# A change to a kernel

A Trainium2 kernel in Tile for eight cores. Each change is traced through the code before it is run; then its result is given, and at the end why.

## The inputs

From the reference program:

~~~python
kernel_name = 'mk_macaron_d1_jaxref_r4_f7536b'
~~~

The reference program's inputs, by name, type and shape, before any split over the cores:

~~~text
L0_attn_x: bfloat16 [4, 1024, 256]
L0_attn_in_proj_w: bfloat16 [2176, 256]
L0_attn_conv_w: bfloat16 [1024, 1, 4]
L0_attn_conv_b: bfloat16 [1024]
L0_attn_A_param: bfloat16 [16, 64, 64]
L0_attn_ln_w: bfloat16 [1024]
L0_attn_ln_b: bfloat16 [1024]
L0_attn_out_proj_w: bfloat16 [256, 1024]
L0_ffn_router_weight: bfloat16 [16, 256]
L0_ffn_e_bias: bfloat16 [16]
L0_ffn_gate_w: bfloat16 [16, 128, 256]
L0_ffn_up_w: bfloat16 [16, 128, 256]
L0_ffn_down_w: bfloat16 [16, 256, 128]
L0_ffn_sh_gate_w: bfloat16 [256, 256]
L0_ffn_sh_up_w: bfloat16 [256, 256]
L0_ffn_sh_down_w: bfloat16 [256, 256]
~~~

## The kernel

This version passes the check below. Parts that the changes do not touch are left out, as marked.

~~~python
import contextlib
from itertools import chain
import concourse.bass as bass
import concourse.tile as tile
from concourse import mybir
from concourse.masks import make_identity
from concourse.replica_groups import get_cc_xor_peer_info
BF = mybir.dt.bfloat16
F32 = mybir.dt.float32
ALU = mybir.AluOpType
ACTF = mybir.ActivationFunctionType
AX = mybir.AxisListType
E = mybir.EngineType
ALL = [list(range(8))]
NE = 16
def run(gen, n=None):
    k = 0
    while n is None or k < n:
        try:
            next(gen)
        except StopIteration:
            return
        k += 1
class Side:
    def __init__(self, *gens):
        self.q = [[0.0, g] for g in gens]
        self.pe = self.vec = 0.0
    def step(self, c):
        start = max(c[0], self.vec)
        try:
            w = next(c[1])
        except StopIteration:
            self.q.remove(c)
            return
        self.vec = start + 0.12
        c[0] = start + 0.2 * (w if isinstance(w, (int, float)) else 1)
    def go(self, pe=None, vec=0.0):
        if pe is None:
            while self.q:
                self.step(min(self.q, key=lambda c: c[0]))
            return
        self.pe += pe
        self.vec += vec
        while self.q:
            c = min(self.q, key=lambda c: c[0])
            if max(c[0], self.vec) > self.pe:
                break
            self.step(c)
        self.pe = max(self.pe, self.vec - 1.5)
        self.vec = max(self.vec, self.pe - 1.5)
    def until(self, ready):
        while not ready() and self.q:
            self.step(min(self.q, key=lambda c: c[0]))
    def add(self, gen):
        self.q.append([max(self.vec, self.pe), gen])
def input_shard_spec():
    eight = (("core_a", "core_b", "hbm"), None, None)
    return {
        "L0_attn_x": (("core_a", "core_b"), "hbm", None),
        "L0_ffn_gate_w": eight,
        "L0_ffn_up_w": eight,
        "L0_ffn_down_w": eight,
    }
class K:
    def __init__(self, tc, ins, outs):
        self.tc, self.nc, self.ins, self.out = tc, tc.nc, ins, outs[0]
    def psum(self, tag, shape, dt=F32):
        return self.pp[tag].tile(shape, dt, name=tag, tag=tag)
    def constants(self):
        nc, cp = self.nc, self.cp
        self.nhalf = cp.tile([128, 4], F32, name="nhalf")
        nc.gpsimd.memset(self.nhalf[:], -0.5)
        self.ident = cp.tile([128, 128], BF, name="ident")
        make_identity(nc, self.ident[:])
    def constants2(self):
        nc, cp = self.nc, self.cp
        self.gthr = cp.tile([128, 2, 4, 4], F32, name="gthr")
# ... lines 78 to 81 left out
        for h in range(2):
            sco = cp.tile([128, 2, 20], F32, name=f"sco{h}")
            nc.gpsimd.memset(sco[:, :, 16:20], 2.5e-21)
            mk = cp.tile([128, 2, 20], F32, name=f"mk{h}")
            nc.gpsimd.memset(mk[:, :, 16:20], -1e30)
            tv = cp.tile([128, 2, 3, 4], F32, name=f"tv{h}")
            nc.gpsimd.memset(tv[:, :, 2, :], -1e30)
            self.rt.append((sco, mk, tv))
    def constants3(self):
        nc, cp = self.nc, self.cp
        self.tri = cp.tile([128, 128], BF, name="tri")
        nc.gpsimd.memset(self.tri[:], 1.0)
        nc.gpsimd.affine_select(out=self.tri[:], in_=self.tri[:], pattern=[[1, 128]], compare_op=ALU.is_ge,
                                fill=0.0, base=0, channel_multiplier=-1)
    def ln_half(self, x, h, xnT, off, xlT=None, light=False, done=None):
        nc, wp = self.nc, self.wp
        st = wp.tile([128, 2, 6], F32, name="st")
        mv = wp.tile([128, 2, 2], F32, name="mv")
        for k in range(2):
            nc.vector.bn_stats(st[:, k, :], x[:, 2 * h + k, :])
            yield
        for k in range(2):
            nc.vector.bn_aggr(mv[:, k, :], st[:, k, :])
        rs = wp.tile([128, 2], F32, name="rs")
        self.rstd(mv[:, :, 1], rs[:], 2)
        yield 6
        xn = wp.tile([128, 2, 256], BF, name="xn")
        for k in range(2):
            nc.vector.tensor_scalar(xn[:, k, :], x[:, 2 * h + k, :], mv[:, k, 0:1], rs[:, k : k + 1],
                                    op0=ALU.subtract, op1=ALU.mult)
        if xlT is not None:
            nb = wp.tile([128, 2], F32, name="nb")
            nc.vector.scalar_tensor_tensor(nb[:], mv[:, :, 0], -1.0, rs[:], op0=ALU.mult, op1=ALU.mult)
            xl = wp.tile([128, 2, 256], BF, name="xl")
            xf = wp.tile([128, 2, 256], F32, name="xf")
            for k in range(2):
                nc.scalar.activation(xf[:, k, :], x[:, 2 * h + k, :], ACTF.Identity, scale=rs[:, k : k + 1], bias=nb[:, k : k + 1])
        yield 4
        ps = self.psum("tp", [128, 2, 256], BF)
        for k in range(2):
            for a in range(2):
                nc.tensor.transpose(ps[:, a, k * 128 : (k + 1) * 128], xn[:, k, a * 128 : (a + 1) * 128], self.ident[:])
        yield 2
        nc.scalar.copy(xnT[:, :, off + h * 256 : off + h * 256 + 256], ps[:])
        if xlT is not None:
            (nc.gpsimd if light else nc.vector).tensor_tensor(xl[:, 0, :], xf[:, 0, :], xn[:, 0, :], op=ALU.subtract)
            nc.gpsimd.tensor_tensor(xl[:, 1, :], xf[:, 1, :], xn[:, 1, :], op=ALU.subtract)
            yield 5
            ps = self.psum("tp", [128, 2, 256], BF)
            for k in range(2):
                for a in range(2):
                    nc.tensor.transpose(ps[:, a, k * 128 : (k + 1) * 128], xl[:, k, a * 128 : (a + 1) * 128], self.ident[:])
            yield 2
            (nc.scalar.copy if light else nc.vector.tensor_copy)(xlT[:], ps[:])
        if done is not None:
            done.append(True)
        yield 2
    def rstd(self, var_ap, out, n):
        nc = self.nc
        nc.vector.tensor_scalar(out, var_ap, 1e-5, None, op0=ALU.add)
        nc.gpsimd.tensor_tensor(out, out, self.nhalf[:, 0:n], op=ALU.pow)
    def route(self, h, xh, xl, res):
        nc, wp = self.nc, self.wp
        ps = self.psum("tp", [128, 2, 16], F32)
        for i in range(2):
            t = slice(i * 128, (i + 1) * 128)
            for k, (src, a) in enumerate(((xh, 0), (xh, 1), (xl, 0), (xl, 1))):
                nc.tensor.matmul(ps[:, i, :], lhsT=src[:, a, t], rhs=self.rwT[:, a, :], start=(k == 0), stop=(k == 3))
        yield 2
        th = wp.tile([128, 2, 16], F32, name="th")
        nc.scalar.activation(th[:], ps[:], ACTF.Tanh, scale=0.5)
        yield 2
        sc = wp.tile([128, 2, 16], F32, name="sc")
# ... lines 155 to 157 left out
        mx = wp.tile([128, 16], F32, name="mx")
        pr = wp.tile([128, 16], F32, name="pr")
# ... lines 160 to 165 left out
        gs = wp.tile([128, 8], F32, name="gs")
        g2 = wp.tile([128, 8], F32, name="g2")
# ... lines 168 to 177 left out
        df = wp.tile([128, 2, 4, 4], F32, name="df")
# ... lines 179 to 183 left out
        cnt = wp.tile([128, 2, 4], F32, name="cnt")
        nc.vector.tensor_reduce(cnt[:], df[:], axis=AX.X, op=ALU.add)
        yield
        mr = wp.tile([128, 2, 20], F32, name="mr")
        ws = wp.tile([128, 2, 20], F32, name="ws")
        sm = wp.tile([128, 2], F32, name="sm")
        wb = wp.tile([128, 2, 16], BF, name="wb")
# ... lines 191 to 215 left out
        wT = wp.tile([16, 256], BF, name="wT")
        nc.vector.tensor_copy(wT[:], pt[:])
        yield
        wB = wp.tile([128, 16, 256], BF, name="wB")
        wd = self.dp.tile([16, 256], BF, name="wd")
        nc.sync.dma_start(out=wd[:, :], in_=wT[:])
        for e in range(0, 16, 4):
            nc.sync.dma_start(out=wB[:, e : e + 4, :].rearrange("p e t -> p (e t)"),
                              in_=wd[e : e + 4, :].rearrange("e t -> (e t)").unsqueeze(0).to_broadcast([128, 1024]))
        res.append(wB)
        yield
    def load_weights(self, x0, xv):
        nc, ins, cp, sp = self.nc, self.ins, self.cp, self.stage
        ipw = ins["L0_attn_in_proj_w"]
        self.own = [sp.tile([128, 6, 128], BF, name=f"own{e}") for e in range(2)]
        self.sh_nat = sp.tile([128, 2, 4, 128], BF, name="sh_nat")
        self.shd = sp.tile([128, 2, 256], BF, name="shd")
        self.rw_nat = sp.tile([16, 256], BF, name="rw_nat")
        self.eb = cp.tile([128, 16], BF, name="eb")
        self.ap_nat = cp.tile([64, 1], BF, name="ap_nat")
        def own(e):
            nc.sync.dma_start(out=self.own[e][:, 0:2, :], in_=ins["L0_ffn_gate_w"][e, :, :].rearrange("i (a h) -> i a h", a=2))
            nc.sync.dma_start(out=self.own[e][:, 2:4, :], in_=ins["L0_ffn_up_w"][e, :, :].rearrange("i (a h) -> i a h", a=2))
            nc.sync.dma_start(out=self.own[e][:, 4:6, :], in_=ins["L0_ffn_down_w"][e, :, :].rearrange("(b p) i -> p b i", p=128))
# ... lines 240 to 250 left out
        self.ip_own = sp.tile([128, 2, 256], BF, name="ip_own")
        for w in range(2):
            nc.sync.dma_start(out=self.ip_own[:, w, :], in_=ipw[w * 1024 : (w + 1) * 1024, :].rearrange("(p j) h -> p j h", j=8)[:, bass.ds(pid, 1), :])
        self.ip16 = sp.tile([128, 256], BF, name="ip16")
        nc.sync.dma_start(out=self.ip16[:], in_=ipw[2048:2176, :])
        self.cw = cp.tile([128, 8, 4], BF, name="cw")
        nc.sync.dma_start(out=self.cw[:], in_=ins["L0_attn_conv_w"][:, :, :].rearrange("(p j) o k -> p j (o k)", j=8))
        self.cdiag = cp.tile([128, 8, 4, 128], BF, name="cdiag")
        self.cb = cp.tile([128, 8], BF, name="cb")
        nc.sync.dma_start(out=self.cb[:], in_=ins["L0_attn_conv_b"][:].rearrange("(p j) -> p j", j=8))
        self.lnw8 = cp.tile([128, 8], BF, name="lnw8")
        nc.sync.dma_start(out=self.lnw8[:], in_=ins["L0_attn_ln_w"][:].rearrange("(p j) -> p j", j=8))
        self.lnb8 = cp.tile([128, 8], BF, name="lnb8")
        nc.sync.dma_start(out=self.lnb8[:], in_=ins["L0_attn_ln_b"][:].rearrange("(p j) -> p j", j=8))
        self.ow_nat = cp.tile([128, 2, 1024], BF, name="ow_nat")
        nc.sync.dma_start(out=self.ow_nat[:], in_=ins["L0_attn_out_proj_w"][:, :].rearrange("(j p) c -> p j c", p=128))
        self.apw = cp.tile([128, 512], BF, name="apw")
        nc.sync.dma_start(out=self.apw[:], in_=ins["L0_attn_A_param"][:, :, :].rearrange("a b n -> (a b) n").rearrange("(p j) n -> p (j n)", j=8))
        self.ap0 = sp.tile([128, 64], BF, name="ap0")
        nc.sync.dma_start(out=self.ap0[:], in_=ins["L0_attn_A_param"][0, 0:1, :].to_broadcast([128, 64]))
        self.wall = [cp.tile([128, 8, 768], BF, name=f"wall{e}") for e in range(2)]
        self.ipT = cp.tile([128, 8, 512], BF, name="ipT")
        self.ipT16 = cp.tile([128, 2, 128], BF, name="ipT16")
        self.wsh = cp.tile([128, 2, 768], BF, name="wsh")
        self.mine = [sp.tile([128, 768], BF, name=f"mine{e}") for e in range(2)]
        self.mine_ip = sp.tile([128, 512], BF, name="mine_ip")
        self.rwT = cp.tile([128, 2, 16], BF, name="rwT")
    def expert(self, q):
        if q == 8:
            return [self.wsh[:, j, :] for j in range(2)]
        return [self.wall[q // 4][:, 2 * (q % 4) + j, :] for j in range(2)]
    def six(self, blocks):
        ps = self.psum("tp", [128, 6, 128], BF)
        for k in range(6):
            self.nc.tensor.transpose(ps[:, k, :], blocks[k], self.ident[:])
        return ps[:].rearrange("p k f -> p (k f)")
    def prep_own(self, e):
        nc = self.nc
        ps = self.six([self.own[e][:, k, :] for k in range(6)])
        nc.vector.tensor_copy(self.mine[e][:, 0:448], ps[:, 0:448])
        nc.scalar.copy(self.mine[e][:, 448:768], ps[:, 448:768])
        self.cw1.remote_dma_broadcast_einops(self.wall[e][:], self.mine[e][:], remote_sem=self.cw1.sems[e], repeat="R p f -> S p R f")
    def prep_ip(self):
        nc = self.nc
        ps = self.psum("tp", [128, 6, 128], BF)
# ... lines 296 to 300 left out
        yield
        nc.scalar.copy(self.mine_ip[:], ps[:, 0:4, :].rearrange("p k f -> p (k f)"))
        nc.vector.tensor_copy(self.ipT16[:], ps[:, 4:6, :])
        self.cw1.remote_dma_broadcast_einops(self.ipT[:], self.mine_ip[:], remote_sem=self.cw1.sems[2], repeat="R p f -> S p R f")
        yield
    def take(self, e):
        dst = self.ipT if e == 2 else self.wall[e]
        self.cw1.wait_inc(self.cw1.sems[e], 16, acquire=[dst[:]])
    def prep_router(self):
        nc = self.nc
        self.ebh = self.cp.tile([128, 2, 16], F32, name="ebh")
        nc.vector.tensor_scalar(self.ebh[:], self.eb[:].unsqueeze(1).to_broadcast([128, 2, 16]), 0.5, None, op0=ALU.add)
        ps = self.psum("tp", [128, 2, 16], BF)
        for a in range(2):
            nc.tensor.transpose(ps[:, a, :], self.rw_nat[:, a * 128 : (a + 1) * 128], self.ident[0:16, 0:16])
        nc.vector.tensor_copy(self.rwT[:], ps[:])
    def prep_shared(self):
        nc = self.nc
        yield 22
        for j in range(2):
            ps = self.six([self.sh_nat[:, j, k, :] for k in range(4)] + [self.shd[:, b, j * 128 : (j + 1) * 128] for b in range(2)])
            yield
            nc.vector.tensor_copy(self.wsh[:, j, 0:512], ps[:, 0:512])
            nc.scalar.mul(self.wsh[:, j, 512:768], ps[:, 512:768], 0.5)
            yield 2
        self.shared_ready = True
    def prep_pool(self):
        nc, cp, sp = self.nc, self.cp, self.stage
        self.cbf = cp.tile([128, 8], F32, name="cbf")
        self.owT = cp.tile([128, 8, 258], BF, name="owT")
        self.lnwf = cp.tile([128, 8], F32, name="lnwf")
        nc.gpsimd.memset(self.owT[:, :, 256:258], 1.0)
        nc.gpsimd.tensor_copy(self.cbf[:], self.cb[:])
        nc.gpsimd.tensor_copy(self.lnwf[:], self.lnw8[:])
    def prep_taps(self, js):
        nc = self.nc
        for j in js:
            nc.gpsimd.tensor_tensor(self.cdiag[:, j, :, :], self.ident[:].unsqueeze(1).to_broadcast([128, 4, 128]),
                                    self.cw[:, j, :].unsqueeze(2).to_broadcast([128, 4, 128]), op=ALU.mult)
    def prep_ssm(self):
        nc, cp, sp = self.nc, self.cp, self.stage
        self.bterm = cp.tile([128, 256], F32, name="bterm")
        owr = cp.tile([128, 8, 256], BF, name="owr")
        Sb = cp.tile([128, 256], F32, name="Sb")
        for q in range(4):
            ps = self.psum("tp", [128, 2, 256], BF)
            for jj in range(2):
                j = q * 2 + jj
                for o in range(2):
                    nc.tensor.transpose(ps[:, jj, o * 128 : (o + 1) * 128],
                                        self.ow_nat[:, o, :].rearrange("p (c j) -> p j c", j=8)[:, j, :], self.ident[:])
            yield 2
            nc.scalar.copy(owr[:, q * 2 : q * 2 + 2, :], ps[:])
            yield 3
        ps = self.psum("tp", [128, 2, 256], F32)
        for w, src in ((0, self.lnw8), (1, self.lnb8)):
            for j in range(8):
                nc.tensor.matmul(ps[:, w, :], lhsT=src[:, j : j + 1].to_broadcast([128, 128]), rhs=owr[:, j, :],
                                 start=(j == 0), stop=(j == 7))
            yield 4
        nc.scalar.activation(Sb[:], ps[:, 0, :], ACTF.Copy, scale=1.0 / 1024)
        nc.scalar.copy(self.bterm[:], ps[:, 1, :])
        yield
        for j in range(8):
            nc.vector.scalar_tensor_tensor(self.owT[:, j, 0:256], owr[:, j, :], self.lnwf[:, j : j + 1], Sb[:], op0=ALU.mult, op1=ALU.subtract)
            yield 2
    def power_exponents(self):
        nc, sp = self.nc, self.stage
        self.io = sp.tile([64, 1024], F32, name="io")
        nc.gpsimd.iota(self.io[:, 0:512], pattern=[[1, 512]], base=1, channel_multiplier=0, allow_small_or_imprecise_dtypes=True)
        nc.gpsimd.iota(self.io[:, 512:1024], pattern=[[-1, 512]], base=511, channel_multiplier=0, allow_small_or_imprecise_dtypes=True)
        self.iom = sp.tile([64, 256], F32, name="iom")
        nc.gpsimd.iota(self.iom[:, 0:128], pattern=[[-1, 128]], base=64, channel_multiplier=0, allow_small_or_imprecise_dtypes=True)
        nc.gpsimd.iota(self.iom[:, 128:256], pattern=[[1, 128]], base=-64, channel_multiplier=0, allow_small_or_imprecise_dtypes=True)
    def prep_powers(self):
        nc, cp = self.nc, self.cp
        a = cp.tile([64, 1], F32, name="a_dec")
        na = cp.tile([64, 1], F32, name="na_dec")
        ac = cp.tile([64, 1], F32, name="ac")
        nc.vector.tensor_scalar(ac[:], self.ap_nat[:], 0.225, None, op0=ALU.min)
        nc.scalar.activation(a[:], ac[:], ACTF.Exp)
        nc.scalar.mul(na[:], a[:], -1.0)
        self.pw = cp.tile([64, 1024], F32, name="pw")
        self.pm = cp.tile([64, 256], F32, name="pm")
        nc.scalar.activation(self.pm[:], self.iom[:], ACTF.Exp, scale=na[:])
        yield
        nc.scalar.activation(self.pw[:], self.io[:], ACTF.Exp, scale=na[:])
    def ffn(self, xh, ready, wres, res, lag, share=False, last=False, order=None):
        nc, hp = self.nc, self.hp
        if not ready:
            self.side.until(lambda: ready)
        acc = None if last else self.psum("acc", [128, 2, 256])
        res.append(acc)
        gate, val, hs = {}, {}, {}
        def up(q):
            if q == 8 and not self.shared_ready:
                self.side.until(lambda: self.shared_ready)
            g = self.psum("gu", [128, 2, 256])
            u = self.psum("gu", [128, 2, 256])
            wt = self.expert(q)
            for o, dst in ((0, g), (256, u)):
                for j in range(2):
                    for a in range(2):
                        nc.tensor.matmul(dst[:, j, :], lhsT=wt[j][:, o + a * 128 : o + a * 128 + 128], rhs=xh[:, a, :], start=(a == 0), stop=(a == 1))
            sg = hp.tile([128, 2, 256], BF, name="sg")
            nc.scalar.activation(sg[:], g[:], ACTF.Silu)
            gate[q], val[q] = sg, u
        def mult(q):
            h = hp.tile([128, 2, 256], BF, name="h", tag="h", bufs=18)
            nc.vector.tensor_tensor(h[:], gate.pop(q)[:], val.pop(q)[:], op=ALU.mult)
            hs[q] = h
        def weigh(q):
            if q < 8:
                self.side.until(lambda: wres)
                (nc.gpsimd if share and q % 2 else nc.vector).tensor_tensor(hs[q][:], hs[q][:], wres[0][:, 2 * q : 2 * q + 2, :], op=ALU.mult)
        def down(q, n, tiles=(0, 1)):
            h = hs[q]
            wt = self.expert(q)
            for j in range(2):
                for i in tiles:
                    nc.tensor.matmul(acc[:, i, :], lhsT=h[:, j, i * 128 : (i + 1) * 128], rhs=wt[j][:, 512:768],
                                     start=(n == 0 and i == 0 and j == 0), stop=(n == 8 and j == 1), skip_group_check=True)
        order = order or [8] + list(range(8))
        for n in range(9 + lag):
            if n < 9:
                up(order[n])
                yield n, 1.05, 0.0
            if 1 <= n <= 9:
                mult(order[n - 1])
                yield n, 0.0, 0.6
            if n >= lag and not last:
                down(order[n - lag], n - lag)
            if lag - 1 <= n < 8 + lag:
                weigh(order[n - lag + 1])
            yield n, 0.53 if n >= lag else 0.0, 0.33 if n >= lag - 1 else 0.0
        if last:
            acc = [self.psum("acc", [128, 256]) for _ in range(2)]
            res[0] = acc
            for i in range(2):
                for n in range(9):
                    for j in range(2):
                        nc.tensor.matmul(acc[i][:], lhsT=hs[order[n]][:, j, i * 128 : (i + 1) * 128], rhs=self.expert(order[n])[j][:, 512:768],
                                         start=(n == 0 and j == 0), stop=(n == 8 and j == 1))
                yield 100 + i, 1.0, 0.0
    def decay_flag(self):
        nc, cp, sp = self.nc, self.cp, self.stage
        E = mybir.EngineType
        ne = sp.tile([128, 8, 64], F32, name="ne")
        big = sp.tile([128, 65], BF, name="big")
        fl = sp.tile([128, 1], BF, name="fl")
        one = sp.tile([128, 1], BF, name="one")
        fi = cp.tile([1, 1], mybir.dt.int32, name="fi")
        apv = self.apw[:].rearrange("p (j n) -> p j n", j=8)
        nc.gpsimd.memset(one[:], 1.0)
        nc.gpsimd.tensor_tensor(ne[:], apv, self.ap0[:].unsqueeze(1).to_broadcast([128, 8, 64]), op=ALU.subtract)
        nc.gpsimd.tensor_tensor(ne[:], ne[:], ne[:], op=ALU.mult)
        nv = ne[:].rearrange("p j n -> p (j n)")
        for w in (256, 128, 64, 32, 16, 8, 4, 2, 1):
            nc.gpsimd.tensor_tensor(nv[:, 0:w], nv[:, 0:w], nv[:, w : 2 * w], op=ALU.add)
        yield
        nc.vector.tensor_scalar(big[:, 0:64], self.ap0[:], 0.22, None, op0=ALU.is_gt)
        nc.vector.tensor_scalar(big[:, 64:65], nv[:, 0:1], 0.0, None, op0=ALU.not_equal)
        yield
        nc.vector.tensor_reduce(fl[:], big[:], axis=AX.X, op=ALU.max)
        yield 6
        ps = self.psum("tp", [1, 1], F32)
        nc.tensor.matmul(ps[:], lhsT=fl[:], rhs=one[:], start=True, stop=True)
        yield 2
        nc.vector.tensor_copy(fi[:], ps[:])
        yield 4
        self.flag = nc.values_load(fi[0:1, 0:1], engines=[E.Pool, E.SP], min_val=0, max_val=128)
        yield
    def scan_setup(self):
        flat = lambda t: t[:].rearrange("p a b -> p (a b)")
        jn = lambda ap: ap.rearrange("p (j n) -> p j n", j=8)
        nt = lambda ap: ap.rearrange("p (n t) -> p n t", n=64)
        f = flat(self.ow_nat).bitcast(F32)
        self.sA, self.sS = jn(f[:, 0:512]), jn(f[:, 512:1024])
        self.sM = self.yg[:, :, 256:384].bitcast(F32)
        self.sE = jn(flat(self.x0).bitcast(F32)[:, 0:512])
        self.sF = jn(flat(self.lo0))
        self.sB, self.sC = nt(flat(self.xc)[:, 0:4096]), nt(self.cdiag[:].rearrange("p j k c -> p (j k c)"))
        self.bcd = self.dp.tile([64, 1024], BF, name="bcd", tag="bcd", bufs=1)
        self.std = self.dp.tile([64, 1024], BF, name="std", tag="std", bufs=1)
    def scan_step(self, t):
        nc = self.nc
        nc.gpsimd.tensor_tensor(self.sM, self.sx[:, :, t : t + 1].to_broadcast([128, 8, 64]),
                                self.sB[:, :, t % 64].unsqueeze(1).to_broadcast([128, 8, 64]), op=ALU.mult)
        nc.gpsimd.tensor_tensor(self.sS, self.sS, self.sA, op=ALU.mult)
        nc.gpsimd.tensor_tensor(self.sS, self.sS, self.sM, op=ALU.add)
    def scan_load(self, dst, w, t):
        self.nc.sync.dma_start(out=dst, in_=self.bcd[:, 512 * w + t : 512 * w + t + 64].unsqueeze(0).to_broadcast([128, 64, 64]))
    def scan_state(self):
        nc = self.nc
        nc.sync.dma_start(out=self.bcd[:, :], in_=self.bcr[0:64, :, :].rearrange("n w t -> n (w t)"))
        nc.gpsimd.memset(self.sM, 2.718281828459045)
        nc.gpsimd.tensor_scalar(self.sE, self.apw[:].rearrange("p (j n) -> p j n", j=8), 5.0, None, op0=ALU.min)
        nc.gpsimd.tensor_tensor(self.sA, self.sM, self.sE, op=ALU.pow)
        nc.gpsimd.tensor_scalar(self.sE, self.sA, -1.0, None, op0=ALU.mult)
        nc.gpsimd.tensor_tensor(self.sA, self.sM, self.sE, op=ALU.pow)
        nc.gpsimd.memset(self.sS, 0.0)
        for t in range(512):
            if t % 64 == 0:
                self.scan_load(self.sB, 0, t)
            self.scan_step(t)
        nc.gpsimd.tensor_copy(self.sF, self.sS)
        nc.sync.dma_start(out=self.std[:, :].rearrange("n (a f) -> (n a) f", a=2), in_=self.sF.rearrange("p j n -> p (j n)"))
        nc.sync.dma_start(out=self.st_out[:], in_=self.std[:, :])
    def scan_outputs(self):
        nc = self.nc
        nc.sync.dma_start(out=self.std[:, :], in_=self.st_in[:])
        nc.sync.dma_start(out=self.sF.rearrange("p j n -> p (j n)"), in_=self.std[:, :].rearrange("n (a f) -> (n a) f", a=2))
        nc.gpsimd.tensor_copy(self.sS, self.sF)
        for t in range(512):
            if t % 64 == 0:
                self.scan_load(self.sB, 0, t)
                self.scan_load(self.sC, 1, t)
            self.scan_step(t)
            nc.gpsimd.tensor_tensor(self.sM, self.sS, self.sC[:, :, t % 64].unsqueeze(1).to_broadcast([128, 8, 64]), op=ALU.mult)
            for w in (32, 16, 8, 4, 2, 1):
                nc.gpsimd.tensor_tensor(self.sM[:, :, 0:w], self.sM[:, :, 0:w], self.sM[:, :, w : 2 * w], op=ALU.add)
            dst = self.yg if t < 256 else self.sz
            nc.gpsimd.tensor_tensor(dst[:, :, t : t + 1], self.sz[:, :, t : t + 1], self.sM[:, :, 0:1], op=ALU.mult)
        nc.gpsimd.tensor_tensor(self.y2[:, :, 0:256], self.yg[:, :, 0:256], self.yg[:, :, 0:256], op=ALU.mult)
        nc.gpsimd.memset(self.Cx[:], 0.0)
        nc.gpsimd.memset(self.sxT[:], 1.0)
        nc.gpsimd.memset(self.G[:], 0.0)
        nc.gpsimd.memset(self.G[0:1, 0, :], 1.0)
    def ssm_tiles(self):
        lt = self.late
        self.xc = lt.tile([128, 8, 516], BF, name="xc")
        self.sx = lt.tile([128, 8, 512], BF, name="sx")
        self.sxT = lt.tile([128, 4, 8, 128], BF, name="sxT")
        self.sz = lt.tile([128, 8, 512], BF, name="sz")
        self.bcr = self.xnT
        self.Bmid = lt.tile([64, 4, 128], BF, name="Bmid")
        self.Bend = lt.tile([64, 4, 128], BF, name="Bend")
        self.Bw = lt.tile([64, 512], BF, name="Bw")
        self.Cmid = lt.tile([64, 4, 128], BF, name="Cmid")
        self.Cx = lt.tile([64, 4, 4, 128], BF, name="Cx")
        self.BwT = lt.tile([128, 4, 64], BF, name="BwT")
        self.st_out = lt.tile([64, 1024], BF, name="st_out")
        self.G = lt.tile([128, 4, 512], BF, name="G")
        self.yg = lt.tile([128, 8, 512], BF, name="yg")
        self.y2 = self.xc
    def proj_x(self, xnT, h):
        nc = self.nc
        t = slice(4 + 256 * h, 260 + 256 * h)
        for q in range(4):
            p = self.psum("gu", [128, 2, 256])
            for j in range(2):
                for a in range(2):
                    nc.tensor.matmul(p[:, j, :], lhsT=self.ipT[:, 2 * q + j, a * 128 : a * 128 + 128], rhs=xnT[:, a, t], start=(a == 0), stop=(a == 1))
            if h == 0 and q % 2:
                nc.vector.tensor_copy(self.xc[:, 2 * q : 2 * q + 2, t], p[:])
            else:
                nc.scalar.copy(self.xc[:, 2 * q : 2 * q + 2, t], p[:])
            yield
    def proj_z(self, xnT, h):
        nc = self.nc
        t = slice(4 + 256 * h, 260 + 256 * h)
        for q in range(4):
            p = self.psum("gu", [128, 2, 256])
            for j in range(2):
                for a in range(2):
                    nc.tensor.matmul(p[:, j, :], lhsT=self.ipT[:, 2 * q + j, 256 + a * 128 : 384 + a * 128], rhs=xnT[:, a, t], start=(a == 0), stop=(a == 1))
            nc.scalar.activation(self.sz[:, 2 * q : 2 * q + 2, 256 * h : 256 * h + 256], p[:], ACTF.Silu)
            yield
    def proj_bc(self, xnT, h):
        nc = self.nc
        t = slice(4 + 256 * h, 260 + 256 * h)
        p = self.psum("gu", [64, 2, 256])
        for w in range(2):
            for a in range(2):
                nc.tensor.matmul(p[:, w, :], lhsT=self.ipT16[:, a, 64 * w : 64 * w + 64], rhs=xnT[:, a, t], start=(a == 0), stop=(a == 1))
        yield
        nc.scalar.copy(self.bcr[0:64, :, 256 * h : 256 * h + 256], p[:])
        bv = p[:, 0, :].rearrange("n (i t) -> n i t", i=2)
        cv = p[:, 1, :].rearrange("n (i t) -> n i t", i=2)
        i2 = slice(2 * h, 2 * h + 2)
        bc = lambda ap: ap.unsqueeze(1).to_broadcast([64, 2, 128])
        nc.vector.tensor_tensor(self.Bw[:, 256 * h : 256 * h + 256], p[:, 0, :], self.pw[:, 512 + 256 * h : 768 + 256 * h], op=ALU.mult)
        yield
        nc.vector.tensor_tensor(self.Bmid[:, i2, :], bv, bc(self.pm[:, 0:128]), op=ALU.mult)
        yield
        nc.vector.tensor_tensor(self.Bend[:, i2, :], bv, bc(self.pw[:, 896:1024]), op=ALU.mult)
        yield
        nc.vector.tensor_tensor(self.Cmid[:, i2, :], cv, bc(self.pm[:, 128:256]), op=ALU.mult)
        yield
        for d in range(2 * h + 2):
            lo = max(d, 2 * h)
            n = 2 * h + 2 - lo
            nc.vector.tensor_tensor(self.Cx[:, d, lo : lo + n, :], cv[:, lo - 2 * h : 2, :],
                                    self.pw[:, d * 128 : (d + 1) * 128].unsqueeze(1).to_broadcast([64, n, 128]), op=ALU.mult)
            yield
    def conv(self, xnT):
        nc = self.nc
        ph = self.psum("tp", [128, 8, 4], F32)
        for j in range(8):
            for a in range(2):
                nc.tensor.matmul(ph[:, j, :], lhsT=self.ipT[:, j, a * 128 : a * 128 + 128], rhs=xnT[:, a, 0:4], start=(a == 0), stop=(a == 1))
        nc.vector.tensor_copy(self.xc[:, :, 0:4], ph[:])
        def back(q):
            pt = self.psum("tp", [128, 4, 2, 128], BF)
            for i in range(4):
                for j in range(2):
                    nc.tensor.transpose(pt[:, i, j, :], self.sx[:, 2 * q + j, i * 128 : (i + 1) * 128], self.ident[:])
            nc.vector.tensor_copy(self.sxT[:, :, 2 * q : 2 * q + 2, :], pt[:])
        for j in range(8):
            p = self.psum("gu", [128, 512])
            for k in range(4):
                nc.tensor.matmul(p[:], lhsT=self.cdiag[:, j, k, :], rhs=self.xc[:, j, 1 + k : 513 + k], start=(k == 0), stop=(k == 3))
            nc.scalar.activation(self.sx[:, j, :], p[:], ACTF.Silu, bias=self.cbf[:, j : j + 1])
            if j >= 3 and j % 2:
                back((j - 3) // 2)
            yield
        pt = self.psum("tp", [128, 4, 64], BF)
        for i in range(4):
            nc.tensor.transpose(pt[:, i, :], self.Bw[:, i * 128 : (i + 1) * 128], self.ident[0:64, 0:64])
        nc.vector.tensor_copy(self.BwT[:], pt[:])
        back(3)
    def state(self):
        nc = self.nc
        for q in range(2):
            ps = self.psum("acc", [64, 512])
            for i in range(4):
                nc.tensor.matmul(ps[:], lhsT=self.BwT[:, i, :], rhs=self.sxT[:, i, q * 4 : q * 4 + 4, :].rearrange("p j c -> p (j c)"),
                                 start=(i == 0), stop=(i == 3))
            nc.vector.tensor_copy(self.st_out[:, q * 512 : (q + 1) * 512], ps[:])
    def gmat(self):
        nc, G = self.nc, self.G
        for j in range(4):
            pg = self.psum("gu", [128, 512])
            o = j * 128
            nc.tensor.matmul(pg[0:64, o : o + 64], lhsT=self.Bmid[:, j, 0:64], rhs=self.Cmid[:, j, 0:64], start=True, stop=True, skip_group_check=True)
            nc.tensor.matmul(pg[:, o + 64 : o + 128], lhsT=self.Bmid[:, j, :], rhs=self.Cmid[:, j, 64:128], start=True, stop=True, skip_group_check=True)
            for i in range(j + 1, 4):
                nc.tensor.matmul(pg[:, i * 128 : (i + 1) * 128], lhsT=self.Bend[:, j, :], rhs=self.Cx[:, i - j - 1, i, :], start=True, stop=True, skip_group_check=True)
            nc.vector.tensor_tensor(G[0:64, j, o : o + 64], pg[0:64, o : o + 64], self.tri[0:64, 0:64], op=ALU.mult)
            nc.vector.tensor_tensor(G[:, j, o + 64 : o + 128], pg[:, o + 64 : o + 128], self.tri[:, 64:128], op=ALU.mult)
            if j < 3:
                nc.scalar.copy(G[:, j, o + 128 : 512], pg[:, o + 128 : 512])
    def y_part(self, h, qs):
        nc = self.nc
        t0 = 256 * h
        for q in qs:
            p = self.psum("gu", [128, 2, 256])
            for jj in range(2):
                j = 2 * q + jj
                for s in range(2 * h + 2):
                    lo = max(s * 128, t0)
                    nc.tensor.matmul(p[:, jj, lo - t0 : 256], lhsT=self.sxT[:, s, j, :], rhs=self.G[:, s, lo : t0 + 256],
                                     start=(s == 0), stop=False, skip_group_check=True)
                for k in range(2):
                    i = 2 * h + k
                    nc.tensor.matmul(p[:, jj, k * 128 : (k + 1) * 128], lhsT=self.st_in[:, j * 128 : (j + 1) * 128], rhs=self.Cx[:, i, i, :],
                                     start=False, stop=(k == 1), skip_group_check=True)
            yield 1.6, 0.0
            j2 = slice(2 * q, 2 * q + 2)
            nc.vector.tensor_tensor(self.yg[:, j2, t0 : t0 + 256], self.sz[:, j2, t0 : t0 + 256], p[:], op=ALU.mult)
            nc.scalar.activation(self.y2[:, j2, t0 : t0 + 256], self.yg[:, j2, t0 : t0 + 256], ACTF.Square)
            yield 0.0, 0.6
    def y_out(self, h, po, q):
        nc = self.nc
        t0 = 256 * h
        for k in range(2):
            t = slice(t0 + k * 128, t0 + (k + 1) * 128)
            for j in (2 * q, 2 * q + 1):
                nc.tensor.matmul(po[k][:, 0:257], lhsT=self.yg[:, j, t], rhs=self.owT[:, j, 0:257],
                                 start=(j == 0), stop=False, skip_group_check=True)
    def y_squares(self, h, po):
        nc = self.nc
        t0 = 256 * h
        for k in range(2):
            t = slice(t0 + k * 128, t0 + (k + 1) * 128)
            for j in range(8):
                nc.tensor.matmul(po[k][:, 257:258], lhsT=self.y2[:, j, t], rhs=self.owT[:, j, 256:257],
                                 start=False, stop=(j == 7), skip_group_check=True)
    def y_norm(self, h, po, x1b, x2):
        nc, wp = self.nc, self.wp
        ss = wp.tile([128, 2, 2], F32, name="ss")
        for k in range(2):
            nc.vector.tensor_scalar(ss[:, k, :], po[k][:, 256:258], 1.0 / 1024, None, op0=ALU.mult)
        yield
        v = wp.tile([128, 2], F32, name="v_ssm")
        nc.vector.tensor_tensor(v[:], ss[:, :, 0], ss[:, :, 0], op=ALU.mult)
        yield
        nc.vector.tensor_tensor(v[:], ss[:, :, 1], v[:], op=ALU.subtract)
        rs = wp.tile([128, 2], F32, name="rs_ssm")
        self.rstd(v[:], rs[:], 2)
        yield 6
        for k in range(2):
            i = 2 * h + k
            nc.vector.scalar_tensor_tensor(x2[:, i, :], po[k][:, 0:256], rs[:, k : k + 1], x1b[:, i, :], op0=ALU.mult, op1=ALU.add)
            yield
    def exchange(self, k, dst, src):
        tc, cc = self.tc, self.cc
        recv = cc.sems[k]
        for arm in tc.SwitchCoreId([mybir.EngineType.Pool], n=128):
            peer = get_cc_xor_peer_info(arm.logical, 1)
            n = bin(peer.peer_dma_mask).count("1")
            if arm.logical % 2 == 0:
                cc.remote_dma(dst[:], src[:], remote_sem=recv, pid=peer.peer_pid, routing_id=peer.peer_routing_id,
                              dma_engine_mask=peer.peer_dma_mask)
            else:
                cc.wait_entry_barrier(synchronizes=[dst[:]])
                cc.wait_inc(recv, n, acquire=[dst[:]])
    def gather(self, k, i, xo):
# ... lines 709 to 717 left out
        for arm in tc.SwitchCoreId([mybir.EngineType.Pool], n=128):
            r = arm.logical % 8
            if r == 0:
                cc.wait_entry_barrier(synchronizes=[dst[:]])
                cc.wait_inc(recv, total, acquire=[dst[:]])
            else:
                peer = get_cc_xor_peer_info(arm.logical, r)
                cc.remote_dma(dst[:, r, :, :], xo[:], remote_sem=recv, pid=peer.peer_pid,
# ... lines 726 to 730 left out
    def run(self):
        tc, nc, ins = self.tc, self.nc, self.ins
        with contextlib.ExitStack() as es:
            self.cp = es.enter_context(tc.sbuf_pool(name="cp", bufs=1))
            self.wp = es.enter_context(tc.sbuf_pool(name="wp", bufs=2))
            self.hp = es.enter_context(tc.sbuf_pool(name="hp", bufs=3))
            self.dp = es.enter_context(tc.tile_pool(name="dp", bufs=2, space=bass.MemoryType.DRAM))
            ses = contextlib.ExitStack()
            self.stage = ses.enter_context(tc.sbuf_pool(name="stage", bufs=1))
            self.pp = {
                "gu": es.enter_context(tc.psum_pool(name="gu", bufs=4)),
                "acc": es.enter_context(tc.psum_pool(name="acc", bufs=2)),
                "tp": es.enter_context(tc.psum_pool(name="tp", bufs=2)),
            }
            cp = self.cp
            x0 = cp.tile([128, 4, 256], BF, name="x0")
            self.st_in = cp.tile([64, 1024], BF, name="st_in")
            self.halo = cp.tile([128, 2, 4], BF, name="halo")
            self.every = {i: cp.tile([128, 8, n, 256], BF, name=f"every{i}") for i, n in ((0, 2), (2, 1), (3, 1))}
            xv = ins["L0_attn_x"][0, :, :].rearrange("(i p) h -> p i h", p=128)
            ces = contextlib.ExitStack()
            with tc.manual_schedule(engines={E.PE, E.DVE, E.Activation, E.Pool, E.SP}):
                self.load_weights(x0, xv)
                self.constants()
                self.body(es, ses, ces, x0)
                ces.close()
    def body(self, es, ses, ces, x0):
        tc, nc, cp = self.tc, self.nc, self.cp
        xnT = cp.tile([128, 2, 512], BF, name="xnT")
        self.xnT, self.x0 = xnT, x0
        xnT2 = cp.tile([128, 2, 516], BF, name="xnT2")
        xnT3 = cp.tile([128, 2, 512], BF, name="xnT3")
        self.xnT3 = xnT3
        x1 = cp.tile([128, 4, 256], F32, name="x1")
        x1b = x1
        x2 = cp.tile([128, 4, 256], F32, name="x2")
        hsend = cp.tile([128, 2, 4], BF, name="hsend")
        hv = lambda t, h: t[:, :, 256 * h : 256 * h + 256]
        i2 = lambda h: slice(2 * h, 2 * h + 2)
        lo = {h: cp.tile([128, 2, 256], BF, name=f"xlT{h}") for h in (1, 0)}
        self.lo0 = lo[0]
        wB = {h: [] for h in range(4)}
        acc = {h: [] for h in range(4)}
        c1 = contextlib.ExitStack()
        self.cw1 = c1.enter_context(tc.collective(replica_groups=ALL, sems=3, shared_outs=[self.wall[0][:], self.wall[1][:], self.ipT[:]]))
        self.shared_ready = False
        rdA, rd3 = [], []
        self.power_exponents()
        self.prep_own(0)
        lnB = self.ln_half(x0, 1, xnT, 0, lo[1])
        run(lnB, 3)
        powers = self.prep_powers()
        run(powers, 1)
        run(lnB, 1)
        self.prep_own(1)
        run(lnB, 2)
        run(powers)
        self.constants2()
        self.prep_router()
        run(lnB)
        ffnB = self.ffn(hv(xnT, 1), [True], wB[0], acc[0], 9, order=[0, 1, 2, 3, 8, 4, 5, 6, 7])
        ffnA = self.ffn(hv(xnT, 0), rdA, wB[1], acc[1], 9)
        def half_a():
            yield 8
            yield from self.ln_half(x0, 0, xnT, 0, lo[0], done=rdA)
            yield from self.route(0, hv(xnT, 0), lo[0], wB[1])
        self.side = side = Side(self.route(1, hv(xnT, 1), lo[1], wB[0]), self.prep_shared(), half_a())
        side.go(1.5)
        self.take(0)
        flag = self.decay_flag()
        def pool_work():
            yield 20
            self.take(1)
            yield 4
            self.prep_taps(range(0, 2))
            yield 4
            yield from self.prep_ip()
            run(flag, 1)
            self.prep_taps(range(2, 5))
            self.prep_pool()
            nc.gpsimd.memset(self.st_in[:].bitcast(F32), 0.0)
            nc.gpsimd.memset(self.halo[:], 0.0)
            for t in self.every.values():
                nc.gpsimd.memset(t[:].bitcast(F32), 0.0)
            self.constants3()
            self.prep_taps(range(5, 8))
            self.take(2)
            c1.close()
            self.cc = ces.enter_context(tc.collective(replica_groups=ALL, sems=5,
                                        shared_outs=[self.halo[:], self.st_in[:]] + [t[:] for t in self.every.values()]))
            yield
        side.add(pool_work())
        for n, pe, vec in ffnB:
            side.go(pe, vec)
            if n >= 9:
                for _ in range(3):
                    n, pe, vec = next(ffnA)
                    side.go(pe, vec)
        side.go()
        def after_b():
            nc.vector.tensor_tensor(x1[:, 2:4, :], x0[:, 2:4, :], acc[0][0][:], op=ALU.add)
            yield 4
            yield from self.ln_half(x1, 1, xnT2, 4)
            nc.vector.tensor_copy(hsend[:], xnT2[:, :, 512:516])
            yield
            self.exchange(0, self.halo, hsend)
            yield
        after = after_b()
        run(after, 4)
        self.side = side = Side(chain(after, flag))
        for n, pe, vec in ffnA:
            side.go(pe, vec)
        side.go()
        ses.close()
        self.late = es.enter_context(tc.sbuf_pool(name="late", bufs=1, reuse_waits="tile"))
        self.ssm_tiles()
        def after_a():
            nc.vector.tensor_tensor(x1[:, 0:2, :], x0[:, 0:2, :], acc[1][0][:], op=ALU.add)
            yield
            yield from self.ln_half(x1, 0, xnT2, 4)
            nc.vector.tensor_copy(xnT2[:, :, 0:4], self.halo[:])
            nc.gpsimd.memset(self.G[64:128, :, :].bitcast(F32), 0.0)
            yield
        def residual():
            for h in (1, 0):
                nc.gpsimd.tensor_tensor(x1b[:, i2(h), :], x1[:, i2(h), :], self.bterm[:].unsqueeze(1).to_broadcast([128, 2, 256]), op=ALU.add)
            yield
        side = Side(after_a())
        bc1 = self.proj_bc(xnT2, 1)
        run(bc1, 1)
        pz = self.proj_z(xnT2, 1)
        for _ in chain(self.proj_x(xnT2, 1), (next(pz) for _ in range(3))):
            side.go(0.55)
        side.go()
        run(self.proj_x(xnT2, 0))
        run(pz)
        late = Side(chain(bc1, self.proj_bc(xnT2, 0)), chain(self.prep_ssm(), residual()))
        for _ in self.conv(xnT2):
            late.go(1.1)
        late.go()
        self.state()
        self.scan_setup()
        with tc.If(self.flag > 0):
            self.scan_state()
        self.exchange(1, self.st_in, self.st_out)
        self.gmat()
        run(self.proj_z(xnT2, 0))
        po = [self.psum("acc", [128, 258]) for _ in range(2)]
        run(self.y_part(0, range(4)))
        with tc.If(self.flag > 0):
            self.scan_outputs()
        for q in range(4):
            self.y_out(0, po, q)
        self.y_squares(0, po)
        self.side = side = Side(chain(self.y_norm(0, po, x1b, x2), self.ln_half(x2, 0, xnT3, 0, lo[0]),
                                      self.route(0, hv(xnT3, 0), lo[0], wB[2])))
        for pe, vec in self.y_part(1, range(4)):
            side.go(pe, vec)
        po = [self.psum("acc", [128, 258]) for _ in range(2)]
        for q in range(4):
            self.y_out(1, po, q)
            side.go(1.05, 0.0)
        self.y_squares(1, po)
        side.add(chain(self.y_norm(1, po, x1b, x2), self.ln_half(x2, 1, xnT3, 0, lo[1], light=True, done=rd3),
                       self.route(1, hv(xnT3, 1), lo[1], wB[3])))
        f2a = self.ffn(hv(xnT3, 0), [True], wB[2], acc[2], 9, share=True)
        ffnB = self.ffn(hv(xnT3, 1), rd3, wB[3], acc[3], 9, last=True)
        for n, pe, vec in f2a:
            side.go(pe, vec)
            if n >= 9:
                for _ in range(3):
                    n, pe, vec = next(ffnB)
                    side.go(pe, vec)
        side.go()
        xo = {i: cp.tile([128, n, 256], BF, name=f"xo{i}") for i, n in ((0, 2), (2, 1), (3, 1))}
        nc.vector.tensor_tensor(xo[0][:], x2[:, 0:2, :], acc[2][0][:], op=ALU.add)
        self.gather(2, 0, xo[0])
        for n, pe, vec in ffnB:
            if n >= 100:
                i = n - 100
                nc.vector.tensor_tensor(xo[2 + i][:, 0, :], x2[:, 2 + i, :], acc[3][0][i][:], op=ALU.add)
                self.gather(3 + i, 2 + i, xo[2 + i])
def kernel(tc: tile.TileContext, ins: dict, outs: list) -> None:
    K(tc, ins, outs).run()
~~~

## The check

Each version is built for the chip and then run in the instruction-level simulator with its race detector on. The run must end, and the outputs must be finite and agree with the reference within bounds. A version can fail by a data race, a semaphore race, a deadlock, NaN or inf, wrong values, a read of memory that it has not written, or a refusal by the build. The simulator fills memory that was never written with NaN and refuses most reads of bytes that still belong to an earlier tile. Tile gives a tile its slot at its first write; tiles of one tag take their slots in the order in which the code first writes them, while other ready work may be reordered; a deadlock over slots is found when the kernel is built.

## Change 1, to the kernel above

~~~diff
--- before.py
+++ after.py
@@ -93,7 +93,7 @@
         nc.gpsimd.memset(self.tri[:], 1.0)
         nc.gpsimd.affine_select(out=self.tri[:], in_=self.tri[:], pattern=[[1, 128]], compare_op=ALU.is_ge,
                                 fill=0.0, base=0, channel_multiplier=-1)
-    def ln_half(self, x, h, xnT, off, xlT=None, light=False, done=None):
+    def ln_half(self, x, h, xnT, off, xlT=None, light=False, done=None, copy=None):
         nc, wp = self.nc, self.wp
         st = wp.tile([128, 2, 6], F32, name="st")
         mv = wp.tile([128, 2, 2], F32, name="mv")
@@ -122,7 +122,7 @@
             for a in range(2):
                 nc.tensor.transpose(ps[:, a, k * 128 : (k + 1) * 128], xn[:, k, a * 128 : (a + 1) * 128], self.ident[:])
         yield 2
-        nc.scalar.copy(xnT[:, :, off + h * 256 : off + h * 256 + 256], ps[:])
+        (copy or nc.scalar.copy)(xnT[:, :, off + h * 256 : off + h * 256 + 256], ps[:])
         if xlT is not None:
             (nc.gpsimd if light else nc.vector).tensor_tensor(xl[:, 0, :], xf[:, 0, :], xn[:, 0, :], op=ALU.subtract)
             nc.gpsimd.tensor_tensor(xl[:, 1, :], xf[:, 1, :], xn[:, 1, :], op=ALU.subtract)
@@ -351,7 +351,8 @@
                                         self.ow_nat[:, o, :].rearrange("p (c j) -> p j c", j=8)[:, j, :], self.ident[:])
             yield 2
             nc.scalar.copy(owr[:, q * 2 : q * 2 + 2, :], ps[:])
-            yield 3
+            yield 4
+        yield 3
         ps = self.psum("tp", [128, 2, 256], F32)
         for w, src in ((0, self.lnw8), (1, self.lnb8)):
             for j in range(8):
@@ -361,9 +362,12 @@
         nc.scalar.activation(Sb[:], ps[:, 0, :], ACTF.Copy, scale=1.0 / 1024)
         nc.scalar.copy(self.bterm[:], ps[:, 1, :])
         yield
+        self.owr, self.Sb = owr, Sb
+    def fold(self):
+        nc, owr, Sb = self.nc, self.owr, self.Sb
         for j in range(8):
             nc.vector.scalar_tensor_tensor(self.owT[:, j, 0:256], owr[:, j, :], self.lnwf[:, j : j + 1], Sb[:], op0=ALU.mult, op1=ALU.subtract)
-            yield 2
+            yield
     def power_exponents(self):
         nc, sp = self.nc, self.stage
         self.io = sp.tile([64, 1024], F32, name="io")
@@ -385,7 +389,7 @@
         nc.scalar.activation(self.pm[:], self.iom[:], ACTF.Exp, scale=na[:])
         yield
         nc.scalar.activation(self.pw[:], self.io[:], ACTF.Exp, scale=na[:])
-    def ffn(self, xh, ready, wres, res, lag, share=False, last=False, order=None):
+    def ffn(self, xh, ready, wres, res, lag, share=(), last=False, order=None):
         nc, hp = self.nc, self.hp
         if not ready:
             self.side.until(lambda: ready)
@@ -412,7 +416,7 @@
         def weigh(q):
             if q < 8:
                 self.side.until(lambda: wres)
-                (nc.gpsimd if share and q % 2 else nc.vector).tensor_tensor(hs[q][:], hs[q][:], wres[0][:, 2 * q : 2 * q + 2, :], op=ALU.mult)
+                (nc.gpsimd if q in share else nc.vector).tensor_tensor(hs[q][:], hs[q][:], wres[0][:, 2 * q : 2 * q + 2, :], op=ALU.mult)
         def down(q, n, tiles=(0, 1)):
             h = hs[q]
             wt = self.expert(q)
@@ -551,7 +555,7 @@
             for j in range(2):
                 for a in range(2):
                     nc.tensor.matmul(p[:, j, :], lhsT=self.ipT[:, 2 * q + j, a * 128 : a * 128 + 128], rhs=xnT[:, a, t], start=(a == 0), stop=(a == 1))
-            if h == 0 and q % 2:
+            if h == 0 and q != 2:
                 nc.vector.tensor_copy(self.xc[:, 2 * q : 2 * q + 2, t], p[:])
             else:
                 nc.scalar.copy(self.xc[:, 2 * q : 2 * q + 2, t], p[:])
@@ -789,7 +793,7 @@
         self.prep_router()
         run(lnB)
         ffnB = self.ffn(hv(xnT, 1), [True], wB[0], acc[0], 9, order=[0, 1, 2, 3, 8, 4, 5, 6, 7])
-        ffnA = self.ffn(hv(xnT, 0), rdA, wB[1], acc[1], 9)
+        ffnA = self.ffn(hv(xnT, 0), rdA, wB[1], acc[1], 9, share=(5, 7))
         def half_a():
             yield 8
             yield from self.ln_half(x0, 0, xnT, 0, lo[0], done=rdA)
@@ -820,24 +824,26 @@
                                         shared_outs=[self.halo[:], self.st_in[:]] + [t[:] for t in self.every.values()]))
             yield
         side.add(pool_work())
+        def after_b():
+            nc.vector.tensor_tensor(x1[:, 2:4, :], x0[:, 2:4, :], acc[0][0][:], op=ALU.add)
+            yield 4
+            yield from self.ln_half(x1, 1, xnT2, 4)
+            nc.vector.tensor_copy(hsend[:], xnT2[:, :, 512:516])
+            yield
+            self.exchange(0, self.halo, hsend)
+            yield
+        after = after_b()
         for n, pe, vec in ffnB:
             side.go(pe, vec)
+            if n == 17:
+                run(after, 2)
             if n >= 9:
                 for _ in range(3):
                     n, pe, vec = next(ffnA)
                     side.go(pe, vec)
         side.go()
-        def after_b():
-            nc.vector.tensor_tensor(x1[:, 2:4, :], x0[:, 2:4, :], acc[0][0][:], op=ALU.add)
-            yield 4
-            yield from self.ln_half(x1, 1, xnT2, 4)
-            nc.vector.tensor_copy(hsend[:], xnT2[:, :, 512:516])
-            yield
-            self.exchange(0, self.halo, hsend)
-            yield
-        after = after_b()
-        run(after, 4)
-        self.side = side = Side(chain(after, flag))
+        run(after, 2)
+        self.side = side = Side(after)
         for n, pe, vec in ffnA:
             side.go(pe, vec)
         side.go()
@@ -847,7 +853,7 @@
         def after_a():
             nc.vector.tensor_tensor(x1[:, 0:2, :], x0[:, 0:2, :], acc[1][0][:], op=ALU.add)
             yield
-            yield from self.ln_half(x1, 0, xnT2, 4)
+            yield from self.ln_half(x1, 0, xnT2, 4, copy=nc.vector.tensor_copy)
             nc.vector.tensor_copy(xnT2[:, :, 0:4], self.halo[:])
             nc.gpsimd.memset(self.G[64:128, :, :].bitcast(F32), 0.0)
             yield
@@ -864,7 +870,7 @@
         side.go()
         run(self.proj_x(xnT2, 0))
         run(pz)
-        late = Side(chain(bc1, self.proj_bc(xnT2, 0)), chain(self.prep_ssm(), residual()))
+        late = Side(chain(bc1, self.proj_bc(xnT2, 0)), chain(flag, self.prep_ssm(), residual()))
         for _ in self.conv(xnT2):
             late.go(1.1)
         late.go()
@@ -874,9 +880,12 @@
             self.scan_state()
         self.exchange(1, self.st_in, self.st_out)
         self.gmat()
-        run(self.proj_z(xnT2, 0))
+        fold = self.fold()
+        for _ in self.proj_z(xnT2, 0):
+            run(fold, 1)
         po = [self.psum("acc", [128, 258]) for _ in range(2)]
-        run(self.y_part(0, range(4)))
+        for _ in self.y_part(0, range(4)):
+            run(fold, 1)
         with tc.If(self.flag > 0):
             self.scan_outputs()
         for q in range(4):
@@ -893,7 +902,7 @@
         self.y_squares(1, po)
         side.add(chain(self.y_norm(1, po, x1b, x2), self.ln_half(x2, 1, xnT3, 0, lo[1], light=True, done=rd3),
                        self.route(1, hv(xnT3, 1), lo[1], wB[3])))
-        f2a = self.ffn(hv(xnT3, 0), [True], wB[2], acc[2], 9, share=True)
+        f2a = self.ffn(hv(xnT3, 0), [True], wB[2], acc[2], 9, share=(1, 3, 5, 7))
         ffnB = self.ffn(hv(xnT3, 1), rd3, wB[3], acc[3], 9, last=True)
         for n, pe, vec in f2a:
             side.go(pe, vec)
~~~

### Trace

1. Hunks in order, without judgement.
- `ln_half` gains `copy=None`, and the PSUM-to-`xnT` copy becomes `(copy or nc.scalar.copy)`.
- `prep_ssm` changes only its pacing yields, then stores `self.owr, self.Sb`. The eight `owT` writes move to a new generator `fold`.
- `ffn` takes `share=()`, and `weigh` tests `q in share`.
- `proj_x` with h=0 sends q=0, 1, 3 to VectorE.
- `ffnA` gets `share=(5, 7)`.
- `after_b` is defined earlier, and its first two steps run at `n == 17` of `ffnB`.
- The remainder of `flag` leaves `Side(chain(after, flag))` and enters `late`, ahead of `prep_ssm`.
- `after_a` copies on VectorE.
- `fold` is stepped between the `proj_z(.,0)` and `y_part(0)` steps.
- `f2a` gets `share=(1, 3, 5, 7)`.

2. The `copy` argument. `nc.vector.tensor_copy(xnT2[...], ps[:])` reads bf16 from PSUM and writes bf16 to SBUF. VectorE may read PSUM at any dtype, so the operand is legal. Both the new copy and the halo copy after it are DVE writes to disjoint columns: 4:260 and 0:4.

3. Does `fold` finish before `owT` is read? `proj_z` yields 4 times, so j=0..3 run. `y_part(0, range(4))` yields 8 times, so j=4..7 run on its first four yields, the fifth call exhausts the generator, and `run` returns on `StopIteration`. All eight columns are issued before `self.y_out(0, po, q)`. Columns 256:258 come from `prep_pool`.

4. Are the sources of `fold` intact by then? `owr`, `Sb` and `lnwf` are in `cp`. `scan_setup` aliases `ow_nat`, `yg`, `x0`, `lo0`, `xc` and `cdiag`, none of them a source of `fold`. `late.go()` drains `prep_ssm` before `self.fold()` is called, so the attributes exist.

5. The `share` tuples. For `ffnB` and the last FFN, `q in ()` is false, so VectorE is used. For `f2a`, (1, 3, 5, 7) equals the odd q of before. For `ffnA`, q=5 and q=7 multiply `h` by `wB`, both SBUF, so GpSimd may do it. The Pool queue also holds `exchange(0, ...)`. There the even cores send without waiting for a send of the odd ones, so likely no circular wait arises from the later multiplies.

6. Is `acc[0]` complete when `after_b` begins? With lag 9, `n=17` performs `down(order[8], 8)` before its single yield, and that call has `stop=(n == 8 and j == 1)`. The add into `x1[:, 2:4]` is issued after that. `run(after, 2)` ends after `bn_stats` k=0, and the later `run(after, 2)` reaches the yield after `rstd`. The total of four steps is unchanged. `ffnA` gets 3 steps for each of ten `ffnB` yields with n>=9, or 30. It yields 28 times through n=9, so it stands at n=11 and cannot run out.

7. `proj_x` for h=0: VectorE reads fp32 PSUM and writes bf16 `xc`. Legal, and the columns 260*h are disjoint from the h=1 write.

8. The moved `flag`. Its memory is `ne = sp.tile(...)`, `big = sp.tile(...)`, `fl = sp.tile(...)`, `one = sp.tile(...)`, with `sp = self.stage`. It also reads `self.ap0`, likewise `sp.tile([128, 64], BF, name="ap0")`. Of the tiles it allocates, only `fi` is in `cp`. `run(flag, 1)` in `pool_work` stops at the first yield: `one` is set and the tree in `nv` is built. The `is_gt` on `self.ap0`, the `not_equal` on `nv`, the reduce, and the matmul on `fl` and `one` are still to come.

9. Where did these run before, and where now? Before, `Side(chain(after, flag))` was drained by `side.go()` just above `ses.close()`. Now `Side(after)` is drained there, `ses.close()` closes the stage pool, and `self.late = ... reuse_waits="tile"` opens. Then `ssm_tiles`, `proj_x(.,1)`, `proj_z`, and `proj_x(.,0)` come before `late` takes its first `flag` step. `big` and `fl` even get their first write after their pool is closed.

10. Do the late tiles cover the stage bytes? Per partition the printed stage tiles, `big`, `fl` and `one` apart, are: own 2x1536, sh_nat 2048, shd 1024, rw_nat 512, ip_own 1024, ip16 256, ap0 128, mine 2x1536, mine_ip 1024, io 4096, iom 1024, ne 2048. That is about 19.3 KB. `xc` alone is 8*516*2 = 8256 bytes, and `sx`, `sxT` and `sz` are 8192 each, all 32.8 KB. Counting `yg` and `G`, the late pool is much larger than the stage, so if it opens where the stage was, it covers `ap0` and `ne`. The exact addresses cannot be read from the code. In allocation order `ap0` would sit near byte 7936, inside `xc`.

11. What happens to the reuse? A tile's release depends on all its accessors, the moved ones included. The first write of a late tile over `ap0` or `ne` must wait for that release, which needs the DVE `tensor_scalar(big...)` instructions. All five engines are under `manual_schedule`, so DVE keeps the written order. Before `big`, DVE has `nc.vector.tensor_copy(self.xc[:, 2 * q : 2 * q + 2, t], p[:])` for q=0, 1, 3, and in `conv` the copy `self.xc[:, :, 0:4]`. `late.go` comes only after a `conv` step. That step also writes `sx` on ScalarE.

12. The cycle: the `xc` write waits for the release of `ap0`; the release waits for `is_gt` on DVE; `is_gt` stands behind the DVE copies into `xc`. If `ne` lies under `sx` instead, the chain is similar through `sx` and the DVE work behind it. Were the reuse not to wait, `is_gt` would read bytes that `xc` already owns, so no reading of the order saves the version. A builder refusal of a tile used after its pool closed is the other way to stop. The Trainium skill does not say which.

13. Weighing. All other hunks close. The fault is that `flag` uses stage tiles after `ses.close()`, certain on every schedule. With releases dependent on all accessors and a fixed engine order, the forecast is a deadlock over slots found at the build, with a stale read or a refusal as the alternatives.

Verdict before the run: it deadlocks (chance of passing: 7 in 100).

### Result

The version deadlocked.

~~~text
concourse.bass_interp.DeadlockException: Deadlock detected!
Tile gu_1103 (needed by I-1104, InstMatmult from kernel.py::557) is waiting for a slot of tag 'gu' (without tag= or offset=, a tile's tag is its name) of pool 'gu' (bufs=4); all of that tag's slots are held by gu_1070, gu_1075, gu_1086, gu_1097.
If the tiles on a line above must be live at the same time, raise bufs= for their tag or give some of them another tag.
Core 0, ins I-1053, BassTilePoolBoundary (release boundary of pool stage) from kernel.py::850 deadlocked waiting for instruction I-1194, InstTensorScalarPtr from kernel.py::465 to complete in instruction I-1053
Core 0, ins I-1053, BassTilePoolBoundary (release boundary of pool stage) from kernel.py::850 deadlocked waiting for instruction I-1195, InstTensorScalarPtr from kernel.py::466 to complete in instruction I-1053
Core 0, ins I-1053, BassTilePoolBoundary (release boundary of pool stage) from kernel.py::850 deadlocked waiting for instruction I-1197, InstTensorReduce from kernel.py::468 to complete in instruction I-1053
Core 0, ins I-1053, BassTilePoolBoundary (release boundary of pool stage) from kernel.py::850 deadlocked waiting for instruction I-1211, InstMatmult from kernel.py::471 to complete in instruction I-1053
Core 0, ins I-1053, BassTilePoolBoundary (release boundary of pool stage) from kernel.py::850 deadlocked waiting for instruction I-10149, BassTileRelease from test.py::544 to start in instruction I-1053
Core 0, ins I-1053, BassTilePoolBoundary (release boundary of pool stage) from kernel.py::850 deadlocked waiting for instruction I-10146, BassTileRelease from test.py::544 to start in instruction I-1053
Core 0, ins I-1053, BassTil
~~~

## Trying a fix

Steps 8, 9 and 11 found it. I-1053, the release boundary of pool stage at line 850, waits for I-1194, I-1195, I-1197 and I-1211, all left in `flag`; gu_1103 then finds no slot. The printed message is cut at its end. The three VectorE steps must precede `ses.close()`, and `fl` and `one` must outlive it.

~~~diff
--- before.py
+++ after.py
@@ -452,6 +452,6 @@
         ne = sp.tile([128, 8, 64], F32, name="ne")
         big = sp.tile([128, 65], BF, name="big")
-        fl = sp.tile([128, 1], BF, name="fl")
-        one = sp.tile([128, 1], BF, name="one")
+        fl = cp.tile([128, 1], BF, name="fl")
+        one = cp.tile([128, 1], BF, name="one")
         fi = cp.tile([1, 1], mybir.dt.int32, name="fi")
         apv = self.apw[:].rearrange("p (j n) -> p j n", j=8)
@@ -848,4 +848,5 @@
             side.go(pe, vec)
         side.go()
+        run(flag, 2)
         ses.close()
         self.late = es.enter_context(tc.sbuf_pool(name="late", bufs=1, reuse_waits="tile"))
~~~

The two steps issue `big` and `fl`, so every use of `ap0`, `ne` and `big` stands before the pool closes. The later matmul, copy and `values_load` use only `cp` and PSUM tiles. `cp` gains two 2-byte columns before padding, far less than moving `ne` would add. The small `tp` tile in `late` is copied out after `yield 2`, so its slot should come free in time. A second fault in another hunk remains possible, but none was found. Chance of passing: 87 in 100.

The patched version passed the check.

The run confirms that issuing the VectorE work before the close and keeping `fl` and `one` in `cp` cures the fault; no other hunk was tested alone, and the patched version was not run on a chip. The matmul, `fi` copy and `values_load` stay in `late`, so only the part of the delay before them is given up. A full `run(flag)` before the close should mend it too, but would undo the whole move of `flag`; it was not run.

## Why change 1 failed

The rule, as the first message shows it: the release boundary of a closed pool waits for the accessors of its tiles, even those written after the close. That writes to tiles of the pool opened there wait, where they lie on the bytes of such tiles, is inferred: the printed part of the message does not list them. PE and DVE keep their written order, so work before the delayed accessors could not let them pass. In the first kernel `Side(chain(after, flag))` was drained before `ses.close()`, which protected all of it.

On a chip. The build stops while the instructions are being ordered, so no program exists and nothing reaches a chip.

The trace in hindsight. The forecast was right. Steps 8 and 9 decided it: stage tiles used past `ses.close()`. Step 11 holds for the DVE copies, but missed the earlier jam: line 557 is the matmul of `proj_x`, and by the order of the code the four held `gu` slots are likely the tile of `proj_bc(xnT2, 1)`, whose readers come only in `late`, and those of q=0, 1, 2 of `proj_x` for h=1. The ScalarE copies of the latter into `xc` likely wait for the release of `ap0`, so q=3 finds no slot, and the delayed matmul stands behind it on PE.

Step 10: "ip16 256" is 512 bytes; the listed tiles then total 19584, and in that order `ap0` starts at 8192, not "near byte 7936", so it would straddle the end of `xc` at 8256. That layout was a guess, with some load lines left out. Step 7: "columns 260*h" should be 4:260 and 260:516; still disjoint.

The first result settles step 12's doubt: a slot deadlock, neither refusal nor stale read. The pass of the patched version bears out step 13's view that the other hunks close.

To carry over. When a change delays part of a generator, list the pool of every tile its remaining steps touch and check that no such step follows the close of that pool while earlier queued work must write tiles of the pool opened after it.
